# A change to a kernel

A Trainium2 kernel in raw Bass. Each change is traced through the code before it is run; then its result is given, and at the end why.

## The inputs

From the reference program:

~~~python
kernel_name = 'mk_adaln_ffn_d1_seqx_r2_6d2b80'
~~~

The reference program's inputs, by name, type and shape:

~~~text
x: float32 [4, 1024, 1024]
cond_2048: float32 [4, 1024]
L0_cond_W_ih: float32 [1024, 3072]
L0_cond_W_hh: float32 [1024, 3072]
L0_cond_b_ih: float32 [3072]
L0_cond_b_hh: float32 [3072]
L0_ffn_ln_gamma: float32 [1024]
L0_ffn_ln_beta: float32 [1024]
L0_ffn_spline_bases: float32 [64, 16, 16]
L0_ffn_spline_slopes: float32 [64, 16, 16]
L0_ffn_output_scale: float32 [64]
~~~

## The kernel

This version passes the check below. Parts that the changes do not touch are left out, as marked.

~~~python
import concourse.bass as bass
from concourse import mybir
from contextlib import ExitStack
F32 = mybir.dt.float32
F16 = mybir.dt.float16
BF16 = mybir.dt.bfloat16
I32 = mybir.dt.int32
ALU = mybir.AluOpType
ACT = mybir.ActivationFunctionType
AX = mybir.AxisListType
BATCH, SEQ, D = 4, 1024, 1024
P = 128
KB = D // P
CHUNKS = 16
LEN = SEQ // CHUNKS
TOKENS = BATCH * SEQ
SETS = 2
COLS = CHUNKS // SETS * BATCH
QUARTERS = P // COLS
QF = D // QUARTERS
# ... lines 21 to 26 stand in the diff
WARM = WARM_HEADS + WARM_FULL
# ... lines 28 to 33 stand in the diff
DIFF_TILE = DIFF_FROM // 2
EARLY = DIFF_TILE - 4
ENDS_TILES = ((0, EARLY), (EARLY, TILES - 2), (TILES - 2, TILES))
ENDS_STEPS = 15
ENDS_MOST = max(b - a for a, b in ENDS_TILES)
NT = 64
SLICE = D // NT
# ... lines 41 to 46 stand in the diff
BW = TOKENS // NBLK
TB = BW // P
CW = 512
CBLOCKS = 3 * D // CW
# ... lines 51 to 55 left out
def input_product(nc, ctx, t, W_ih, W_hh, b_ih, b_hh, xT, gi_dram, slopes, gamma, beta, gamma_t, beta_t,
                  out_scale, sign_dram, x_rows, hs_dram):
    def sb(name, shape, dt=F32):
        return ctx.enter_context(nc.sbuf_tensor(name, shape, dt))
    def sem(name):
        return ctx.enter_context(nc.semaphore(name))
    w_hi, w_lo = t["w_hi"], t["w_lo"]
# ... lines 63 to 83 left out
    rows_begun = sem("rows_begun")
# ... lines 85 to 88 left out
    with nc.Block() as block:
        @block.sync
        def _(sp):
# ... lines 92 to 94 left out
                    sp.wait_ge(w_lo_ready, j - 1)
                sp.dma_start(wstage[:, j % 2], w_piece(src.rearrange("(k p) n -> p k n", p=P), m)).then_inc(w_loaded[j % 2], 16)
            def load_x(n, k):
# ... lines 98 to 105 stand in the diff
            load_x(0, 2 * KX)
            load_x(0, 3 * KX)
            load_w(2, W_ih, 2)
            load_w(3, W_ih, 3)
            sp.dma_start(bias_row[:].rearrange("p q f -> p (q f)"), b_ih.broadcast_to([P, 3 * D])).then_inc(bias_loaded, 16)
            for q in range(QUARTERS):
                sp.dma_start(bias_h[:, q], b_hh[:, q * QW:q * QW + RZ].broadcast_to([P, RZ])).then_inc(bias_loaded, 16)
            for m in range(4, PIECES):
                load_w(m, W_ih, m)
            for q in range(QUARTERS):
                sp.dma_start(t["bias_hn"][q * COLS:(q + 1) * COLS, :],
                             b_hh[:, q * QW + RZ:(q + 1) * QW].broadcast_to([COLS, QF])).then_inc(rows_loaded, 16)
            sp.dma_start(slope_rows[:].rearrange("t j g -> t (j g)"), slopes[:]).then_inc(slopes_loaded, 16)
            sp.dma_start(t["gamma_s"][:], gamma.broadcast_to([P, D])).then_inc(rows_loaded, 16)
            sp.dma_start(t["beta_s"][:], beta.broadcast_to([P, D])).then_inc(rows_loaded, 16)
# ... lines 121 to 125 left out
            sp.sem_inc(wait_carrier, 1)
# ... lines 127 to 134 left out
            with sp.Fori(1, NBLK - 1) as n:
                sp.wait_ge(x_hi_ready, n * XPARTS + XPARTS)
                sp.sem_inc(wait_carrier, 1)
                sp.wait_ge(x_lo_ready, n * XPARTS + XPARTS)
                sp.sem_inc(wait_carrier, 1)
# ... lines 140 to 145 left out
            sp.wait_ge(rows_begun, (NBLK - 1) * 16)
        def split_w_hi(act, j, m):
            act.wait_ge(w_loaded[j % 2], 16 * (j // 2 + 1))
            nc.scalar.activation(w_piece(w_hi, m), wstage[:, j % 2], ACT.Copy, scale=W_SCALE).then_inc(w_hi_ready, 1)
        def split_x_hi(act, n, buf, k):
            act.wait_ge(x_loaded[k // KX], n * 16 + 16)
            nc.scalar.activation(x_hi[:, buf, k:k + KX], xstage[:, k:k + KX], ACT.Copy, scale=S_SCALE).then_inc(x_hi_ready, 1)
        def store_gi(act, n, e):
            cb, tb = divmod(e, TB)
            act.wait_ge(acc_free, n * ACCS + (BANKS + e + 1))
            act.dma_start(gi_dram[bass.ds(n * BW + tb * P, P), cb * CW:(cb + 1) * CW], out_stage[:, tb]).then_inc(gi_stored[tb], 16)
        @block.scalar
        def _(act):
# ... lines 159 to 170 left out
            with act.Fori(1, NBLK - 1, 2) as n:
                for u in range(2):
                    for e in range(ACCS):
                        if e == 8:
                            act.wait_ge(acc_ready, (n + u) * ACCS)
                            act.sem_inc(wait_carrier, 1)
# ... lines 177 to 204 left out
        def _(dve):
# ... lines 206 to 223 left out
            nc.vector.tensor_tensor(t["beta_s"][:], t["beta_s"][:], sign_b[:], ALU.mult).then_inc(rows_ready, 1)
# ... lines 225 to 240 left out
        def _(pe):
            def products(u, e, ks):
                cb, tb = divmod(e, TB)
                for k in ks:
                    hi, lo = x_hi[:, u, k, tb * P:(tb + 1) * P], x_lo[:, u, k, tb * P:(tb + 1) * P]
# ... lines 246 to 250 left out
            def whole(n, u, e):
                pe.wait_ge(acc_free, n * ACCS + (e + 1))
                products(u, e, range(KB)).then_inc(acc_ready, 1)
# ... lines 254 to 282 left out
def recurrence(nc, ctx, t, h0, gi_dram, sums_dram, states_dram, hs_dram, x_rows, y_rows, tables):
    def sb(name, shape, dt=F32):
        return ctx.enter_context(nc.sbuf_tensor(name, shape, dt))
    def pb(name, shape, dt=F32):
        return ctx.enter_context(nc.psum_tensor(name, shape, dt))
    def sem(name):
        return ctx.enter_context(nc.semaphore(name))
    def set_sems(name):
        return [sem(f"{name}_{'ab'[s]}") for s in range(SETS)]
    def slot_sems(name):
        return [[sem(f"{name}_{'ab'[s]}{u}") for u in range(2)] for s in range(SETS)]
# ... lines 294 to 302 stand in the diff
    not_z = sb("not_z", [P, SETS, QF])
    rn = sb("rn", [P, SETS, QF])
    n_sum = sb("n_sum", [P, SETS, QF])
    n_act = sb("n_act", [P, SETS, QF])
    z_old = sb("z_old", [P, SETS, QF])
# ... lines 308 to 317 left out
    h_tok = sb("h_tok", [P, D])
# ... lines 319 to 335 left out
    row_now = sb("row_now", [P, 1], I32)
    affine_left = sb("affine_left", [NT, 2, 2 * SLICE])
# ... lines 338 to 344 stand in the diff
    rz_bank = [pb(f"rz_bank{s}", [P, 512]) for s in range(SETS)]
    n_bank = [pb(f"n_bank{s}", [P, 512]) for s in range(SETS)]
# ... lines 347 to 361 stand in the diff
                         "pass_judged", "first_judged"))
    y_begun, y_added, h_tok_loaded, sum_ready, mean_ready, square_ready, var_ready, rstd_ready, shift_ready = (
        sem(n) for n in ("y_begun", "y_added", "h_tok_loaded", "sum_ready", "mean_ready", "square_ready", "var_ready",
# ... lines 365 to 372 left out
    FULL, HEADS, KEPT, DIFFS, LAST = range(5)
    def pair_of(p, i):
        return p * TILES + i + WARM // 2
    def steps_to(it, u):
        return it * 2 + (u + 1)
    def from_diffs(it):
# ... lines 379 to 384 stand in the diff
        body(0, True)
        eng.wait_ge(pass_judged, 1)
        eng.sem_inc(wait_carrier, 1)
        with eng.If(eng.value_load(flag[0:1, 0:1], min_val=0, max_val=P) > 0):
            with eng.Fori(1, CHUNKS + 1) as p:
                with eng.If(eng.value_load(flag[0:1, 0:1], min_val=0, max_val=P) > 0):
                    body(p, False)
                    eng.wait_ge(pass_judged, p + 1)
                    eng.sem_inc(wait_carrier, 1)
    with nc.Block() as block:
        def pe_products(s, w, state, first, closing):
            for bank, a, b in ((rz_bank[s], 0, RZ), (n_bank[s], RZ, QW)):
                for j in range(JB):
                    for q in range(QUARTERS):
                        last = nc.tensor.matmul(bank[q * COLS:(q + 1) * COLS, 0:b - a], state[:, s, j], w[:, j, q * QW + a:q * QW + b],
                                                start=first and j == 0, stop=closing and j == JB - 1, skip_group_check=True)
                if closing:
                    last.then_inc((rz_done if a == 0 else n_done)[s], 1)
# ... lines 403 to 408 stand in the diff
                    pe_products(s, w_lo, hi, False, False)
# ... lines 410 to 416 stand in the diff
                if after[s]:
                    after[s]()
        def pe_turn(pe, T):
            pe.wait_ge(hit_ready, T)
            pe.sem_inc(wait_carrier, 1)
            nc.tensor.transpose(hit_bank[0:NT, 0:P], hit[:], t["ident"][:]).then_inc(hit_turned, 1)
        def pe_affine(pe, p, batch):
            a, b = ENDS_TILES[batch]
            pe.wait_ge(hit_t_ready, p * TILES + b)
            pe.sem_inc(wait_carrier, 1)
# ... lines 427 to 431 left out
        def _(pe):
            pe.sem_inc(hit_turned, 1)
# ... lines 434 to 439 left out
            def one_pass(p, first):
# ... lines 441 to 462 left out
                nc.tensor.matmul(misc_bank[:, 64:65], t["ones"][:], gap_over[:], start=True, stop=True)\
                  .then_inc(gap_summed, 1)
                pe_turn(pe, T)
                pe_affine(pe, p, 2)
# ... lines 467 to 475 stand in the diff
            nc.scalar.activation(n_act[:, s], n_sum[:, s], ACT.Tanh).then_inc(n_ready[s], 1)
            if after_tanh:
                after_tanh()
# ... lines 479 to 484 stand in the diff
            nc.scalar.activation(state_out[:, s], flat(h_turned[:, s]), ACT.Copy, scale=S_SCALE).then_inc(state_out_ready[s], 1)
        def act_diff(act, it, u, s):
            act.wait_ge(hi_ready[s], steps_to(it, u) + 2)
            nc.scalar.activation(rz[:, s, 0:QF], flat(hi[:, s]), ACT.Square,
                                 accum_out=diff_norm2[:, s, bass.ds(from_diffs(it) + (u + 1), 1)]).then_inc(diff_seen[s], 1)
        def act_sum(act, T):
            act.wait_ge(h_tok_loaded, T * 16)
            nc.scalar.activation(xhat[:], h_tok[:], ACT.Copy, accum_out=row_sum[:]).then_inc(sum_ready, 1)
        def act_squares(act, T):
            act.wait_ge(sum_ready, T)
            nc.scalar.activation(neg_mean[:], row_sum[:], ACT.Copy, scale=-1.0 / D).then_inc(mean_ready, 1)
            act.wait_ge(mean_ready, T)
            nc.scalar.activation(xhat[:], h_tok[:], ACT.Square, bias=neg_mean[:], accum_out=square_sum[:]).then_inc(square_ready, 1)
# ... lines 498 to 509 left out
        def _(act):
            for s in range(SETS):
                act.sem_inc(hi_ready[s], 1)
            with act.Fori(0, WARM_HEADS // 2) as it:
                for u in range(2):
                    for s in range(SETS):
                        act_step(act, it, u, s, 0, HEADS)
            for s in range(SETS):
                act_keep(act, WARM_HEADS // 2 - 1, 1, s)
# ... lines 519 to 525 stand in the diff
                for s in range(SETS):
                    act.wait_ge(turned[s], steps_to(pair_of(p, -1), 1) + turns)
                    nc.scalar.activation(hi[:, s], h_turned[:, s], ACT.Copy, scale=S_SCALE).then_inc(hi_ready[s], 1)
# ... lines 529 to 531 left out
                def tile(i, modes, routed):
# ... lines 533 to 542 left out
                    act_step(act, it, 1, 1, turns, modes[1], after_gates=(lambda: act_hit(act, T - 1, i - 2)) if routed else None,
                             after_tanh=lambda: act_normalise(act, T, i - 1))
# ... lines 545 to 560 left out
                act_hit(act, T, TILES - 1)
            passes(act, one_pass)
# ... lines 563 to 595 stand in the diff
                dve.wait_ge(state_out_ready[s], it * 2 + (u + 1 - WARM_HEADS))
            nc.vector.transpose(flat(h_turned[:, s]), h_new).then_inc(turned[s], 1)
            if mode in (DIFFS, LAST):
                dve.wait_ge(turned[s], n + (seeds - 1))
                dve.wait_ge(warm_state_loaded[s][u], from_diffs(it) * 8 + 16 * (1 + u))
                if mode == DIFFS:
                    dve.wait_ge(diff_seen[s], from_diffs(it) + (u + 1))
                nc.vector.scalar_tensor_tensor(out=flat(hi[:, s]), in0=flat(h_turned[:, s]), scalar=S_SCALE, in1=warm_state[:, s, u],
# ... lines 604 to 609 stand in the diff
                                           op0=ALU.mult, op1=ALU.subtract).then_inc(lo_ready[s], 1)
        def dve_signed(dve, T):
            dve.wait_ge(xhat_ready, T)
            nc.vector.tensor_tensor(signed[:], xhat[:], t["gamma_s"][:], ALU.mult).then_inc(scaled_ready, 1)
            dve.wait_ge(scaled_ready, T)
            nc.vector.tensor_tensor(signed[:], signed[:], t["beta_s"][:], ALU.add).then_inc(signed_ready, 1)
        def dve_route(dve, T):
# ... lines 617 to 636 left out
            nc.vector.scalar_tensor_tensor(out=hit_ids[:], in0=keys[:], scalar=best[:], in1=t["tile_ids"][:],
                                           op0=ALU.is_equal, op1=ALU.mult, accum_out=tile_id[:]).then_inc(tile_id_ready, 1)
        def dve_ends(dve, p, batch, part):
# ... lines 640 to 647 left out
            def of_experts(ap):
                return ap.rearrange("p (i o) -> p i o", o=1).broadcast_to([P, n, NT])
            scaled, records = normal[:, 0:n], t["records"][:, a:b]
            low, high = tok_ends[:, 0, 0:n], tok_ends[:, 1, 0:n]
            hit_ends, by_expert = ends_hit[:, 0:n], ends_hit[:, 0:n].rearrange("p i t -> p t i")
# ... lines 653 to 658 stand in the diff
                dve.sem_inc(wait_carrier, 1)
                step(3, nc.vector.tensor_tensor(scaled, scaled, affine[:, a:b, 0:SLICE], ALU.mult))
                step(4, nc.vector.tensor_tensor(records, scaled, affine[:, a:b, SLICE:2 * SLICE], ALU.add))
# ... lines 662 to 671 left out
            else:
                step(13, nc.vector.tensor_tensor(hit_ends, hit_ends, miss[:, 0:n], ALU.subtract))
                step(14, nc.vector.tensor_reduce(batch_ends[:, 1], by_expert, AX.X, ALU.max))
                step(15, nc.vector.tensor_tensor(t["ends"][:, 1], batch_ends[:, 1], t["ends"][:, 1] if batch else batch_ends[:, 1], ALU.max))
        @block.vector
# ... lines 677 to 683 stand in the diff
                        dve_step(dve, it, u, s, 1, HEADS)
            for s in range(SETS):
                dve_low(dve, s, WARM_HEADS + 1)
                dve.sem_inc(lo_ready[s], WARM_HEADS)
# ... lines 688 to 692 left out
            def begin(p, first):
                last = steps_to(pair_of(p, -1), 1)
                for s in range(SETS):
# ... lines 696 to 704 stand in the diff
                    dve.wait_ge(start_shifted, 64)
                for s in range(SETS):
# ... lines 707 to 712 left out
            def one_pass(p, first):
# ... lines 714 to 734 left out
                if first:
                    tile(DIFF_TILE - 2, (FULL, FULL), True, 0)
                    tile(DIFF_TILE - 1, (FULL, LAST), True, 2)
                    with dve.Fori(DIFF_TILE, TILES) as i:
# ... lines 739 to 744 stand in the diff
                    dve.wait_ge(h_ready[s], last)
                nc.vector.tensor_copy(next_start[:, 1], h[:, 0, 1]).then_inc(start_step, 1)
                dve_route(dve, T - 1)
                if not first:
# ... lines 749 to 753 left out
                nc.vector.tensor_tensor(gap_all[:], next_start[:], h_start[:], ALU.subtract).then_inc(gap_step, 1)
# ... lines 755 to 757 left out
                if first:
                    for s in range(SETS):
                        dve.wait_ge(diff_seen[s], WARM_FULL + 1)
                    nc.vector.tensor_scalar(gap_beyond[:], gap[:], TOLERANCE, None, ALU.is_gt).then_inc(first_judged, 1)
                    nc.vector.tensor_tensor(diff_both[:], diff_norm2[:, 0], diff_norm2[:, 1], ALU.add).then_inc(first_judged, 1)
# ... lines 763 to 779 left out
        def pool_scale(pool, T, tile):
            pool.wait_ge(square_ready, T)
            pool.sem_inc(wait_carrier, 1)
            nc.gpsimd.tensor_scalar(var_eps[:], square_sum[:], 1.0 / D, LN_EPS, ALU.mult, ALU.add).then_inc(var_ready, 1)
            pool.wait_ge(var_ready, T)
            nc.gpsimd.tensor_tensor(rstd[:, one(tile)], var_eps[:], t["neg_half"][:], ALU.pow).then_inc(rstd_ready, 1)
            pool.wait_ge(rstd_ready, T)
            nc.gpsimd.tensor_tensor(shift[:, one(tile)], neg_mean[:], rstd[:, one(tile)], ALU.mult).then_inc(shift_ready, 1)
        def pool_add(pool, T, tile):
# ... lines 789 to 795 stand in the diff
            pool.wait_ge(row_known, T * 2 - 1)
            pool.sem_inc(wait_carrier, 1)
            nc.gpsimd.tensor_copy(row_now[:], row_f[:]).then_inc(row_known, 1)
            nc.gpsimd.tensor_copy(t["row_i"][:, one(tile)], row_f[:])
            nc.gpsimd.tensor_copy(hits[:, one(tile)].rearrange("p o t -> p (o t)"), hit[:]).then_inc(hit_kept, 1)
            pool.wait_ge(row_known, T * 2)
# ... lines 802 to 808 stand in the diff
            pool.sem_inc(wait_carrier, 1)
            nc.gpsimd.tensor_copy(t["picks"][:, one(tile)].rearrange("p o j -> p (o j)"), pick_now[:]).then_inc(pick_kept, 1)
        @block.gpsimd
# ... lines 812 to 822 stand in the diff
                ins.then_inc(split_step, 1)
                pool.wait_ge(split_step, done[0])
# ... lines 825 to 847 left out
            passes(pool, one_pass)
        def gi_rows(pos, s, q, a, b):
# ... lines 850 to 873 stand in the diff
        def store_h(sp, it, tile, s, u):
# ... lines 875 to 893 stand in the diff
            for q in range(QUARTERS):
# ... lines 895 to 902 stand in the diff
                sp.sem_inc(sums_stored[s], 16)
                sp.sem_inc(state_stored[s], 16)
# ... lines 905 to 907 left out
            sp.dma_start(curves, tables[:]).then_inc(curves_loaded, 16)
            for q in range(QUARTERS):
                sp.dma_start(next_start[q * COLS:q * COLS + BATCH, 0], h0[q]).then_inc(h0_loaded, 16)
# ... lines 911 to 915 left out
            for s in range(SETS):
                store_state(sp, WARM_HEADS // 2 - 1, s, 1)
            with sp.Fori(WARM_HEADS // 2, WARM // 2 - 1) as it:
# ... lines 919 to 925 stand in the diff
                for u in range(2):
# ... lines 927 to 933 stand in the diff
                if first:
                    shift_starts(sp, WARM // 2 - 1)
                begin_y(sp, 0)
                if first:
                    for s in range(SETS):
                        sp.wait_ge(sums_stored[s], (WARM_FULL + 1) * 16)
                        sp.wait_ge(state_stored[s], (WARM_FULL + 2) * 16)
                    for s in range(SETS):
                        load_state(sp, DIFF_FROM - 1, s, 1)
                def steps(i, after):
# ... lines 944 to 952 left out
                def next_diffs(i):
                    def load(s, u):
                        load_sums(sp, i * 2 + (2 + u), s, u)
                        sp.wait_ge(hi_ready[s], steps_to(pair_of(0, i), u) + 2)
                        sp.sem_inc(wait_carrier, 1)
                        load_state(sp, i * 2 + (2 + u), s, u)
                    return load
                def rows(i, load):
# ... lines 961 to 975 left out
                sp.wait_ge(y_added, p * (TILES * 16) + TILES * 16)
                sp.sem_inc(wait_carrier, 1)
            passes(sp, one_pass)
def spline(nc, ctx, t, y_slices):
    def sb(name, shape, dt=F32):
        return ctx.enter_context(nc.sbuf_tensor(name, shape, dt))
    def sem(name):
        return ctx.enter_context(nc.semaphore(name))
    rows, hits_t, curve_parts, row_i, records = t["rows"], t["hits_t"], t["curve_parts"], t["row_i"], t["records"]
# ... lines 985 to 1005 left out
    GROUPS, at = [], 0
    while at < TILES:
        GROUPS.append((at, min(at + (3 if len(GROUPS) % 2 else 4), TILES)))
        at = GROUPS[-1][1]
# ... lines 1010 to 1016 left out
    def curves_of(g):
        a, b = GROUPS[g]
        first = 4 * (g % 2)
        return curve_bank[:, first:first + b - a].rearrange("p i (j c g) -> p (i j) c g", c=2, g=GRID)
    with nc.Block() as block:
# ... lines 1022 to 1049 left out
        def _(dve):
# ... lines 1051 to 1058 left out
            split_exactly(nc.vector, dve, [row_parts[:, i] for i in range(3)], [row_left[:, i] for i in range(2)],
                          rows[:, ROW_SCALE:ROW], step).then_inc(rows_split, 1)
            def wide(ap):
                return ap.rearrange("p (i o) -> p i o", o=1).broadcast_to([P, ap.shape[1], SLICE])
            def cells(n):
                a, b = CELLS[n]
                s = slice(a, b)
                scale, tile_id, low, high = (per_tok[:, s, f] for f in range(4))
# ... lines 1067 to 1086 left out
            def choose(g):
# ... lines 1088 to 1095 left out
                base, slope = (curve[:, :, c, 0].rearrange("p (i j) -> p i j", j=SLICE) for c in range(2))
                step(nc.vector.tensor_tensor(rise[:, s], slope, local[:, s], ALU.mult))
                nc.vector.tensor_tensor(value[:, s], base, rise[:, s], ALU.add).then_inc(curve_used, 1)
                dve.wait_ge(curve_used, g + 1)
                nc.vector.tensor_tensor(delta[:, s], value[:, s], wide(per_tok[:, s, 0]), ALU.mult).then_inc(delta_ready, 1)
# ... lines 1101 to 1106 left out
        def _(pool):
            for g, (a, b) in enumerate(GROUPS):
                pool.wait_ge(delta_ready, g + 1)
                for i in range(a, b):
                    pool.indirect_dma_start(out=y_slices[:], out_offset=bass.IndirectOffsetOnAxis(ap=row_i[:, i:i + 1], axis=0),
                                            in_=delta[:, i], in_offset=None, compute_op=ALU.add).then_inc(added, 16)
            pool.wait_ge(added, 16 * TILES)
def constants(nc, t):
    made = t["const_made"]
    with nc.Block() as block:
        @block.gpsimd
        def _(pool):
            nc.gpsimd.memset(t["ident"][:], 0.0).then_inc(made, 1)
# ... lines 1120 to 1140 stand in the diff
            "w_hi": ([P, KB, 3 * D], F16), "w_lo": ([P, KB, 3 * D], F16),
# ... lines 1142 to 1148 stand in the diff
        t = {n: ctx.enter_context(nc.sbuf_tensor(n, s, d)) for n, (s, d) in shapes.items()}
        t["const_made"] = ctx.enter_context(nc.semaphore("const_made"))
        constants(nc, t)
        with ExitStack() as phase:
# ... lines 1153 to 1157 left out
        t["row_i"] = ctx.enter_context(nc.sbuf_tensor("row_i", [P, TILES], I32))
        t["affine_parts"] = ctx.enter_context(nc.sbuf_tensor("affine_parts", [NT, 3, 2 * SLICE], BF16))
        t["hits"] = ctx.enter_context(nc.sbuf_tensor("hits", [P, TILES, NT], BF16))
        t["records"] = ctx.enter_context(nc.sbuf_tensor("records", [P, TILES, SLICE], F32))
        t["ends"] = ctx.enter_context(nc.sbuf_tensor("ends", [P, 2, NT], F32))
        t["hits_t"] = ctx.enter_context(nc.sbuf_tensor("hits_t", [NT, TILES, P], BF16))
# ... lines 1164 to 1172 stand in the diff
    import concourse.bacc as bacc
    from concourse.bass_utils import run_bass_kernel_spmd
    def lay(a):
        return np.ascontiguousarray(a)
    def by_quarter(a):
        a = np.asarray(a)
        return a.reshape(-1, 3, QUARTERS, QF).transpose(0, 2, 1, 3).reshape(-1, 3 * D)
    x = np.asarray(x)
    steps = x.reshape(BATCH, CHUNKS // SETS, SETS, TILES, 2, D)
# ... lines 1182 to 1188 stand in the diff
        "gamma": lay(np.asarray(L0_ffn_ln_gamma).reshape(1, D)), "beta": lay(np.asarray(L0_ffn_ln_beta).reshape(1, D)),
        "gamma_t": lay(np.asarray(L0_ffn_ln_gamma).reshape(NT, SLICE)),
        "beta_t": lay(np.asarray(L0_ffn_ln_beta).reshape(NT, SLICE)),
        "slopes": lay(np.asarray(L0_ffn_spline_slopes).reshape(NT, SLICE * GRID)),
        "tables": lay(np.stack([np.asarray(L0_ffn_spline_bases).reshape(NT, SLICE, GRID),
                                np.asarray(L0_ffn_spline_slopes).reshape(NT, SLICE, GRID)], axis=2).reshape(NT, -1)),
        "out_scale": lay(np.asarray(L0_ffn_output_scale).reshape(NT, 1)),
# ... lines 1196 to 1203 stand in the diff
~~~

## The check

Each version is built for the chip and then run in the instruction-level simulator with its race detector on. The run must end, and the outputs must be finite and agree with the reference within bounds. A version can fail by a data race, a semaphore race, a deadlock, NaN or inf, wrong values, a read of memory that it has not written, or a refusal by the build. The simulator fills memory that was never written with NaN and refuses most reads of bytes that still belong to an earlier tile. The race detector takes semaphore waits and drains, with what follows from them, as order. Queue order serves between TensorE's matmuls and transposes, except in the row-tile case below; on another engine it does not order a compute instruction's write after an earlier compute instruction's read, whatever the distance. It also counts as data races, when nothing orders them, two engines on one PSUM bank and 32-partition quadrant, reads included; two matmuls from different row tiles of one tiling mode into one bank and quadrant; and two Pool instructions in which different Q7 cores both read or both write the same 16 partitions, the cores being counted from each operand's start partition. A wait on an engine's compute instruction covers its earlier compute instructions. Most reads of SBUF or PSUM bytes last written under another tensor's name are refused, padding included.

## Change 1, to the kernel above

~~~diff
--- before.py
+++ after.py
@@ -21,6 +21,7 @@
 JB = QF // COLS
 QW = 3 * QF
 RZ = 2 * QF
+RECORD = QW + QF
 POS = SETS * COLS
 WARM_HEADS = 24
 WARM_FULL = 20
@@ -28,6 +29,7 @@
 TILES = LEN // 2
 W_SCALE, S_SCALE = 1024.0, 256.0
 UNSCALE = 1.0 / (W_SCALE * S_SCALE)
+SUM_SCALE = 16.0
 TOLERANCE = 2.0 ** -20
 DIFF_BOUND = 2.0 ** -8
 DIFF_FROM = LEN - WARM_FULL
@@ -41,6 +43,7 @@
 GRID = 16
 PER_CLUSTER = 8
 CLUSTERS = NT // PER_CLUSTER
+QSLICES = QF // SLICE
 LN_EPS = 1e-5
 BIG = 1e30
 NBLK = 8
@@ -98,8 +101,8 @@
                 sp.dma_start(xstage[:, k:k + KX], xT.rearrange("(k p) n -> p k n", p=P)[:, k:k + KX, bass.ds(n * BW, BW)])\
                   .then_inc(x_loaded[k // KX], 16)
             def begin_rows(i, count):
-                sp.dma_start(hs_dram[bass.ds(i, count)].rearrange("i p f -> (i p) f"),
-                             x_rows[bass.ds(i, count)].rearrange("i p f -> (i p) f")).then_inc(rows_begun, 16)
+                sp.dma_start(hs_dram[bass.ds(i, count)].rearrange("i q p f -> (i q p) f"),
+                             x_rows[bass.ds(i, count)].rearrange("i q p f -> (i q p) f")).then_inc(rows_begun, 16)
             for j in range(2):
                 load_w(j, W_ih, j)
                 load_x(0, j * KX)
@@ -294,9 +297,10 @@
     w_hi, w_lo, h, hi, flag = t["w_hi"], t["w_lo"], t["h"], t["hi"], t["flag"]
     lo = sb("lo", [P, SETS, JB, COLS], F16)
     h_turned = sb("h_turned", [P, SETS, JB, COLS])
-    gi = sb("gi", [P, SETS, 2, QW])
-    gi_n = sb("gi_n", [P, SETS, 2, QF])
+    gi = sb("gi", [P, SETS, 2, RECORD])
     sums = sb("sums", [P, SETS, QW])
+    saved = sb("saved", [P, SETS, 2, QW], F16)
+    saved_in = [[gi[:, s, u, 0:QW].bitcast(F16).rearrange("p (a f) -> p a f", a=2) for u in range(2)] for s in range(SETS)]
     warm_state = sb("warm_state", [P, SETS, 2, QF])
     state_out = warm_state[:, :, 0]
     rz = sb("rz", [P, SETS, RZ])
@@ -338,7 +342,7 @@
     normal = sb("normal", [P, ENDS_MOST, SLICE])
     tok_ends = sb("tok_ends", [P, 2, ENDS_MOST])
     miss = sb("miss", [P, ENDS_MOST, NT])
-    ends_hit = sb("ends_hit", [P, ENDS_MOST, NT])
+    ends_hit = saved[:].rearrange("p s a f -> p (s a f)").bitcast(F32)[:, 0:ENDS_MOST * NT].rearrange("p (i t) -> p i t", t=NT)
     batch_ends = sb("batch_ends", [P, 2, NT])
     curves, *curves_left = (a[0:NT, 0:2 * SLICE * GRID] for a in (xhat, signed, h_tok))
     rstd, shift, hits, hits_t = t["rstd"], t["shift"], t["hits"], t["hits_t"]
@@ -347,15 +351,15 @@
     hit_bank = pb("hit_bank", [P, 512])
     misc_bank = pb("misc_bank", [P, 512])
     affine = pb("affine", [P, TILES, 2 * SLICE])
-    gi_loaded, gi_n_loaded, warm_state_loaded, h_stored = (
-        slot_sems(n) for n in ("gi_loaded", "gi_n_loaded", "warm_state_loaded", "h_stored"))
+    gi_loaded, warm_state_loaded, h_stored = (slot_sems(n) for n in ("gi_loaded", "warm_state_loaded", "h_stored"))
     rz_done, n_done = set_sems("rz_done"), set_sems("n_done")
     rz_sum_ready, hn_ready, rn_ready, n_sum_ready, z_old_ready, new_n_ready, h_ready, turned = (
         set_sems(n) for n in ("rz_sum_ready", "hn_ready", "rn_ready", "n_sum_ready", "z_old_ready", "new_n_ready", "h_ready", "turned"))
     rz_ready, not_z_ready, n_ready, hi_ready, lo_ready = (
         set_sems(n) for n in ("rz_ready", "not_z_ready", "n_ready", "hi_ready", "lo_ready"))
-    sums_stored, state_out_ready, state_stored, diff_seen = (
-        set_sems(n) for n in ("sums_stored", "state_out_ready", "state_stored", "diff_seen"))
+    saved_hi_ready, saved_lo_ready = set_sems("saved_hi_ready"), set_sems("saved_lo_ready")
+    sums_stored, gi_kept, state_out_ready, state_stored, diff_seen = (
+        set_sems(n) for n in ("sums_stored", "gi_kept", "state_out_ready", "state_stored", "diff_seen"))
     curves_loaded, split_step = sem("curves_loaded"), sem("split_step")
     h0_loaded, start_shifted, start_step, gap_step, gap_ready, gap_summed, pass_judged, first_judged = (
         sem(n) for n in ("h0_loaded", "start_shifted", "start_step", "gap_step", "gap_ready", "gap_summed",
@@ -379,6 +383,8 @@
         return it * 2 - pair_of(0, DIFF_TILE) * 2
     def one(i):
         return slice(i, i + 1) if isinstance(i, int) else bass.ds(i, 1)
+    def whole(rows, tile):
+        return rows[one(tile)].rearrange("o q p f -> (o q p) f")
     def flat(ap):
         return ap.rearrange("p j f -> p (j f)")
     def passes(eng, body):
@@ -403,6 +409,17 @@
         def pe_step(pe, it, u, seeds, mode=FULL):
             for s in range(SETS):
                 before = it * 2 + (u + seeds)
+                if mode == DIFFS:
+                    pe.wait_ge(gi_loaded[s][u], it * 64 + 64)
+                    pe.sem_inc(wait_carrier, 1)
+                    pe.wait_ge(not_z_ready[s], it * 2 + u)
+                    pe.sem_inc(wait_carrier, 1)
+                    pe.wait_ge(rn_ready[s], it * 2 + u)
+                    pe.sem_inc(wait_carrier, 1)
+                    for bank, a, b in ((rz_bank[s], 0, RZ), (n_bank[s], RZ, QW)):
+                        for part in range(2):
+                            nc.tensor.matmul(bank[:, 0:b - a], t["ident_sum"][:], saved_in[s][u][:, part, a:b],
+                                             start=part == 0, stop=False, skip_group_check=True)
                 pe.wait_ge(hi_ready[s], before)
                 if mode == FULL:
                     pe_products(s, w_hi, hi, True, False)
@@ -410,7 +427,7 @@
                     pe.wait_ge(lo_ready[s], before)
                     pe_products(s, w_hi, lo, False, True)
                 else:
-                    pe_products(s, w_hi, hi, True, True)
+                    pe_products(s, w_hi, hi, mode == HEADS, True)
                 yield s
         def pe_run(pe, it, u, seeds, mode=FULL, after=(None, None)):
             for s in pe_step(pe, it, u, seeds, mode):
@@ -467,9 +484,14 @@
             passes(pe, one_pass)
         def act_step(act, it, u, s, turns, mode=FULL, after_gates=None, after_tanh=None):
             n = steps_to(it, u)
-            act.wait_ge(rz_sum_ready[s], n)
-            nc.scalar.activation(rz[:, s], sums[:, s, 0:RZ], ACT.Sigmoid).then_inc(rz_ready[s], 1)
-            nc.scalar.activation(not_z[:, s], sums[:, s, QF:RZ], ACT.Sigmoid, scale=-1.0).then_inc(not_z_ready[s], 1)
+            if mode == DIFFS:
+                act.wait_ge(rz_done[s], n)
+                nc.scalar.activation(rz[:, s], rz_bank[s][:], ACT.Sigmoid, scale=UNSCALE).then_inc(rz_ready[s], 1)
+                nc.scalar.activation(not_z[:, s], rz_bank[s][:, QF:RZ], ACT.Sigmoid, scale=-UNSCALE).then_inc(not_z_ready[s], 1)
+            else:
+                act.wait_ge(rz_sum_ready[s], n)
+                nc.scalar.activation(rz[:, s], sums[:, s, 0:RZ], ACT.Sigmoid).then_inc(rz_ready[s], 1)
+                nc.scalar.activation(not_z[:, s], sums[:, s, QF:RZ], ACT.Sigmoid, scale=-1.0).then_inc(not_z_ready[s], 1)
             if after_gates:
                 after_gates()
             act.wait_ge(n_sum_ready[s], n)
@@ -479,6 +501,10 @@
             if mode not in (DIFFS, LAST):
                 act.wait_ge(turned[s], n + turns)
                 nc.scalar.activation(hi[:, s], h_turned[:, s], ACT.Copy, scale=S_SCALE).then_inc(hi_ready[s], 1)
+        def act_save(act, it, u, s):
+            act.wait_ge(hn_ready[s], steps_to(it, u))
+            act.wait_ge(sums_stored[s], it * 32 + (u * 16 + 16 - WARM_HEADS * 16))
+            nc.scalar.activation(saved[:, s, 0], sums[:, s], ACT.Copy, scale=SUM_SCALE).then_inc(saved_hi_ready[s], 1)
         def act_keep(act, it, u, s):
             act.wait_ge(turned[s], steps_to(it, u))
             act.wait_ge(state_stored[s], it * 32 + (u * 16 + 32 - WARM_HEADS * 16))
@@ -519,7 +545,7 @@
             with act.Fori(WARM_HEADS // 2, WARM // 2) as it:
                 for u in range(2):
                     for s in range(SETS):
-                        act_step(act, it, u, s, 0)
+                        act_step(act, it, u, s, 0, after_tanh=lambda: act_save(act, it, u, s))
                         act_keep(act, it, u, s)
             def one_pass(p, first):
                 turns = p + 1
@@ -563,33 +589,35 @@
         def dve_step(dve, it, u, s, seeds, mode=FULL):
             n = steps_to(it, u)
             h_old, h_new = h[:, s, 1 - u], h[:, s, u]
-            dve.wait_ge(rz_done[s], n)
-            dve.wait_ge(gi_loaded[s][u], it * 64 + 64)
-            if mode == KEPT:
-                dve.wait_ge(sums_stored[s], it * 32 + (u * 16 + 16 - WARM_HEADS * 16))
-            nc.vector.scalar_tensor_tensor(out=sums[:, s, 0:RZ], in0=rz_bank[s][:], scalar=UNSCALE, in1=gi[:, s, u, 0:RZ],
-                                           op0=ALU.mult, op1=ALU.add).then_inc(rz_sum_ready[s], 1)
-            dve.wait_ge(n_done[s], n)
-            nc.vector.scalar_tensor_tensor(out=sums[:, s, RZ:QW], in0=n_bank[s][:, 0:QF], scalar=UNSCALE,
-                                           in1=gi[:, s, u, RZ:QW] if mode == DIFFS else t["bias_hn"][:],
-                                           op0=ALU.mult, op1=ALU.add).then_inc(hn_ready[s], 1)
-            dve.wait_ge(rz_ready[s], n)
-            dve.wait_ge(hn_ready[s], n)
-            nc.vector.tensor_tensor(rn[:, s], sums[:, s, RZ:QW], rz[:, s, 0:QF], ALU.mult).then_inc(rn_ready[s], 1)
+            if mode == DIFFS:
+                dve.wait_ge(n_done[s], n)
+                dve.wait_ge(rz_ready[s], n)
+                nc.vector.scalar_tensor_tensor(out=rn[:, s], in0=n_bank[s][:, 0:QF], scalar=UNSCALE, in1=rz[:, s, 0:QF],
+                                               op0=ALU.mult, op1=ALU.mult).then_inc(rn_ready[s], 1)
+            else:
+                dve.wait_ge(rz_done[s], n)
+                dve.wait_ge(gi_loaded[s][u], it * 64 + 64)
+                nc.vector.scalar_tensor_tensor(out=sums[:, s, 0:RZ], in0=rz_bank[s][:], scalar=UNSCALE, in1=gi[:, s, u, 0:RZ],
+                                               op0=ALU.mult, op1=ALU.add).then_inc(rz_sum_ready[s], 1)
+                dve.wait_ge(n_done[s], n)
+                nc.vector.scalar_tensor_tensor(out=sums[:, s, RZ:QW], in0=n_bank[s][:, 0:QF], scalar=UNSCALE, in1=t["bias_hn"][:],
+                                               op0=ALU.mult, op1=ALU.add).then_inc(hn_ready[s], 1)
+                dve.wait_ge(rz_ready[s], n)
+                dve.wait_ge(hn_ready[s], n)
+                nc.vector.tensor_tensor(rn[:, s], sums[:, s, RZ:QW], rz[:, s, 0:QF], ALU.mult).then_inc(rn_ready[s], 1)
             dve.wait_ge(rn_ready[s], n)
             if mode == DIFFS:
-                dve.wait_ge(gi_n_loaded[s][u], from_diffs(it) * 32 + 64)
-            nc.vector.tensor_tensor(n_sum[:, s], rn[:, s], gi_n[:, s, u] if mode == DIFFS else gi[:, s, u, RZ:QW], ALU.add)\
+                dve.wait_ge(gi_loaded[s][u], it * 64 + 64)
+            nc.vector.tensor_tensor(n_sum[:, s], rn[:, s], gi[:, s, u, QW:RECORD] if mode == DIFFS else gi[:, s, u, RZ:QW], ALU.add)\
               .then_inc(n_sum_ready[s], 1)
-            if mode != HEADS:
-                nc.vector.tensor_tensor(z_old[:, s], rz[:, s, QF:RZ], h_old, ALU.mult).then_inc(z_old_ready[s], 1)
+            nc.vector.tensor_tensor(z_old[:, s], rz[:, s, QF:RZ], h_old, ALU.mult).then_inc(z_old_ready[s], 1)
             dve.wait_ge(not_z_ready[s], n)
             dve.wait_ge(n_ready[s], n)
             nc.vector.tensor_tensor(new_n[:, s], not_z[:, s], n_act[:, s], ALU.mult).then_inc(new_n_ready[s], 1)
             dve.wait_ge(z_old_ready[s], n)
             dve.wait_ge(new_n_ready[s], n)
             if mode not in (HEADS, KEPT):
-                dve.wait_ge(h_stored[s][u], it * 64 + (64 - pair_of(0, 0) * 64))
+                dve.wait_ge(h_stored[s][u], it * 16 + (16 - pair_of(0, 0) * 16))
             nc.vector.tensor_tensor(h_new, new_n[:, s], z_old[:, s], ALU.add).then_inc(h_ready[s], 1)
             dve.wait_ge(h_ready[s], n)
             if mode == KEPT:
@@ -604,6 +632,10 @@
                                                op0=ALU.mult, op1=ALU.subtract).then_inc(hi_ready[s], 1)
             elif mode != HEADS:
                 dve_low(dve, s, n + seeds)
+            if mode == KEPT:
+                dve.wait_ge(saved_hi_ready[s], it * 2 + (u + 1 - WARM_HEADS))
+                nc.vector.scalar_tensor_tensor(out=saved[:, s, 1], in0=sums[:, s], scalar=SUM_SCALE, in1=saved[:, s, 0],
+                                               op0=ALU.mult, op1=ALU.subtract).then_inc(saved_lo_ready[s], 1)
         def dve_low(dve, s, n):
             dve.wait_ge(hi_ready[s], n)
             nc.vector.scalar_tensor_tensor(out=lo[:, s], in0=h_turned[:, s], scalar=S_SCALE, in1=hi[:, s],
@@ -653,6 +685,8 @@
             if part == 0:
                 dve.wait_ge(pick_kept, p * TILES + (b + 1))
                 dve.sem_inc(wait_carrier, 1)
+                for s in range(SETS):
+                    dve.wait_ge(sums_stored[s], (WARM_FULL + 1) * 16)
                 step(1, nc.vector.tensor_tensor(scaled, t["picks"][:, a:b], of_slice(rstd[:, a:b]), ALU.mult))
                 step(2, nc.vector.tensor_tensor(scaled, scaled, of_slice(shift[:, a:b]), ALU.add))
                 dve.wait_ge(affine_ready, p * len(ENDS_TILES) + (batch + 1))
@@ -677,7 +711,7 @@
         def _(dve):
             for s in range(SETS):
                 for u in range(2):
-                    dve.sem_inc(h_stored[s][u], 64)
+                    dve.sem_inc(h_stored[s][u], 16)
             with dve.Fori(0, WARM_HEADS // 2) as it:
                 for u in range(2):
                     for s in range(SETS):
@@ -696,9 +730,8 @@
                     dve.wait_ge(lo_ready[s], last + (p + 1))
                     if first:
                         dve.wait_ge(state_out_ready[s], WARM_FULL + 1)
-                        dve.wait_ge(sums_stored[s], WARM_FULL * 16 + 16)
                     else:
-                        dve.wait_ge(h_stored[s][1], p * (TILES * 64) + 64)
+                        dve.wait_ge(h_stored[s][1], p * (TILES * 16) + 16)
                 if first:
                     nc.vector.tensor_copy(next_start[:, 1], h[:, 0, 1]).then_inc(start_step, 1)
                     dve.wait_ge(start_step, 1)
@@ -739,6 +772,8 @@
                         tile(i, (DIFFS, DIFFS), True)
                     for s in range(SETS):
                         dve.sem_inc(lo_ready[s], WARM_FULL + 1)
+                        dve.sem_inc(rz_sum_ready[s], WARM_FULL)
+                        dve.sem_inc(hn_ready[s], WARM_FULL)
                 T = p * TILES + TILES
                 last = steps_to(pair_of(p, TILES - 1), 1)
                 for s in range(SETS):
@@ -789,7 +824,8 @@
             pool.wait_ge(h_tok_loaded, T * 16)
             pool.wait_ge(y_begun, T * 16)
             pool.sem_inc(wait_carrier, 1)
-            pool.dma_start(y_rows[one(tile)].rearrange("o p f -> p (o f)"), h_tok[:], accum_op=ALU.add).then_inc(y_added, 16)
+            pool.dma_start(whole(y_rows, tile), whole(hs_dram, tile), accum_op=ALU.add, max_dma_last_dim=4096)\
+              .then_inc(y_added, 16)
         def pool_keep(pool, T, tile):
             pool.wait_ge(tile_id_ready, T)
             nc.gpsimd.tensor_tensor(row_f[:], tile_id[:], t["token_row"][:, one(tile)], ALU.add).then_inc(row_known, 1)
@@ -802,7 +838,7 @@
             pool.wait_ge(pick_kept, T)
             pool.sem_inc(wait_carrier, 1)
             pool.indirect_dma_start(out=pick_now[:], out_offset=None,
-                                    in_=hs_dram.rearrange("i p (t j) -> (i p t) j", j=SLICE),
+                                    in_=hs_dram.rearrange("i q p (k j) -> (i q p k) j", j=SLICE),
                                     in_offset=bass.IndirectOffsetOnAxis(ap=row_now[:, 0:1], axis=0)).then_inc(picked, 16)
         def pool_pick(pool, T, tile):
             pool.wait_ge(picked, T * 16)
@@ -812,11 +848,6 @@
         def _(pool):
             pool.sem_inc(hit_kept, 1)
             pool.sem_inc(pick_kept, 1)
-            with pool.Fori(0, WARM_HEADS // 2) as it:
-                for u in range(2):
-                    for s in range(SETS):
-                        pool.wait_ge(rz_ready[s], steps_to(it, u))
-                        nc.gpsimd.tensor_tensor(z_old[:, s], rz[:, s, QF:RZ], h[:, s, 1 - u], ALU.mult).then_inc(z_old_ready[s], 1)
             done = [0]
             def step(ins):
                 done[0] += 1
@@ -850,24 +881,27 @@
             return gi_dram[bass.ds(pos * POS + s * COLS, COLS), q * QW + a:q * QW + b]
         def load_gi(sp, pos, s, u):
             for q in range(QUARTERS):
-                sp.dma_start(gi[q * COLS:(q + 1) * COLS, s, u], gi_rows(pos, s, q, 0, QW)).then_inc(gi_loaded[s][u], 16)
-        def gi_used(sp, it, s, u):
+                sp.dma_start(gi[q * COLS:(q + 1) * COLS, s, u, 0:QW], gi_rows(pos, s, q, 0, QW)).then_inc(gi_loaded[s][u], 16)
+        def gi_used(sp, it, s, u, kept=False):
+            if kept:
+                sp.wait_ge(gi_kept[s], it * 32 + (u * 16 + 16 - WARM_HEADS * 16))
+                sp.sem_inc(wait_carrier, 1)
             sp.wait_ge(n_sum_ready[s], steps_to(it, u))
             sp.sem_inc(wait_carrier, 1)
         def store_sums(sp, it, s, u):
-            sp.wait_ge(hn_ready[s], steps_to(it, u))
+            record = sums_dram[bass.ds(it * 2 + (u - WARM_HEADS), 1), s].rearrange("o p f -> p (o f)")
+            sp.dma_start(record[:, QW:RECORD], gi[:, s, u, RZ:QW]).then_inc(gi_kept[s], 16)
+            sp.wait_ge(saved_lo_ready[s], it * 2 + (u + 1 - WARM_HEADS))
             sp.sem_inc(wait_carrier, 1)
-            sp.dma_start(sums_dram[bass.ds(it * 2 + (u - WARM_HEADS), 1), s].rearrange("o p f -> p (o f)"), sums[:, s])\
-              .then_inc(sums_stored[s], 16)
+            sp.dma_start(record[:, 0:QW], saved[:, s].rearrange("p a f -> p (a f)").bitcast(F32)).then_inc(sums_stored[s], 16)
         def store_state(sp, it, s, u):
             sp.wait_ge(state_out_ready[s], it * 2 + (u + 2 - WARM_HEADS))
             sp.sem_inc(wait_carrier, 1)
             sp.dma_start(states_dram[bass.ds(it * 2 + (u + 1 - WARM_HEADS), 1), s].rearrange("o p f -> p (o f)"), state_out[:, s])\
               .then_inc(state_stored[s], 16)
         def load_sums(sp, pos, s, u):
-            sp.dma_start(gi[:, s, u], sums_dram[bass.ds(pos - DIFF_FROM, 1), s].rearrange("o p f -> p (o f)")).then_inc(gi_loaded[s][u], 64)
-            for q in range(QUARTERS):
-                sp.dma_start(gi_n[q * COLS:(q + 1) * COLS, s, u], gi_rows(pos, s, q, RZ, QW)).then_inc(gi_n_loaded[s][u], 16)
+            sp.dma_start(gi[:, s, u], sums_dram[bass.ds(pos - DIFF_FROM, 1), s].rearrange("o p f -> p (o f)"))\
+              .then_inc(gi_loaded[s][u], 64)
         def load_state(sp, pos, s, u):
             sp.dma_start(warm_state[:, s, u], states_dram[bass.ds(pos - (DIFF_FROM - 1), 1), s].rearrange("o p f -> p (o f)"))\
               .then_inc(warm_state_loaded[s][u], 16)
@@ -875,19 +909,19 @@
             sp.wait_ge(h_ready[s], steps_to(it, u))
             sp.sem_inc(wait_carrier, 1)
             at = (u * SETS + s) * COLS
-            for q in range(QUARTERS):
-                sp.dma_start(hs_dram[bass.ds(tile, 1), at:at + COLS, q * QF:(q + 1) * QF].rearrange("o t f -> t (o f)"),
-                             h[q * COLS:(q + 1) * COLS, s, u]).then_inc(h_stored[s][u], 16)
+            sp.dma_start(hs_dram[bass.ds(tile, 1), :, at:at + COLS].rearrange("o q t f -> (o q) t f"), h[:, s, u])\
+              .then_inc(h_stored[s][u], 16)
         def load_h_tok(sp, T, tile):
             for s in range(SETS):
                 for u in range(2):
-                    sp.wait_ge(h_stored[s][u], T * 64 + 64)
+                    sp.wait_ge(h_stored[s][u], T * 16 + 16)
                     sp.sem_inc(wait_carrier, 1)
             sp.wait_ge(y_added, T * 16 - 16)
             sp.sem_inc(wait_carrier, 1)
             sp.wait_ge(xhat_ready, T - 1)
             sp.sem_inc(wait_carrier, 1)
-            sp.dma_start(h_tok[:], hs_dram[bass.ds(tile, 1)].rearrange("o p f -> p (o f)")).then_inc(h_tok_loaded, 16)
+            sp.dma_start(h_tok[:].rearrange("p (q f) -> p q f", q=QUARTERS), hs_dram[bass.ds(tile, 1)].rearrange("o q p f -> p (o q) f"))\
+              .then_inc(h_tok_loaded, 16)
         def shift_starts(sp, it):
             sp.wait_ge(h_ready[1], steps_to(it, 1))
             sp.sem_inc(wait_carrier, 1)
@@ -895,8 +929,7 @@
                 sp.dma_start(next_start[q * COLS + BATCH:(q + 1) * COLS, 0], h[q * COLS:(q + 1) * COLS - BATCH, 1, 1])\
                   .then_inc(start_shifted, 16)
         def begin_y(sp, tile):
-            sp.dma_start(y_rows[one(tile)].rearrange("o p f -> (o p) f"), x_rows[one(tile)].rearrange("o p f -> (o p) f"))\
-              .then_inc(y_begun, 16)
+            sp.dma_start(whole(y_rows, tile), whole(x_rows, tile)).then_inc(y_begun, 16)
         @block.sync
         def _(sp):
             for s in range(SETS):
@@ -919,7 +952,7 @@
                 for u in range(2):
                     for s in range(SETS):
                         store_sums(sp, it, s, u)
-                        gi_used(sp, it, s, u)
+                        gi_used(sp, it, s, u, True)
                         load_gi(sp, it * 2 + (LEN - WARM + 2 + u), s, u)
                         store_state(sp, it, s, u)
             def one_pass(p, first):
@@ -927,7 +960,7 @@
                     for s in range(SETS):
                         if first:
                             store_sums(sp, WARM // 2 - 1, s, u)
-                        gi_used(sp, pair_of(p, -1), s, u)
+                        gi_used(sp, pair_of(p, -1), s, u, first)
                         load_gi(sp, u, s, u)
                         if first:
                             store_state(sp, WARM // 2 - 1, s, u)
@@ -1120,21 +1153,25 @@
             pool.wait_ge(made, 1)
             nc.gpsimd.affine_select(out=t["ident"][:], in_=t["ident"][:], compare_op=ALU.not_equal, fill=1.0, base=0,
                                     pattern=[[-1, P]], channel_multiplier=1)
+            nc.gpsimd.memset(t["ident_sum"][:], 0.0).then_inc(made, 1)
+            pool.wait_ge(made, 2)
+            nc.gpsimd.affine_select(out=t["ident_sum"][:], in_=t["ident_sum"][:], compare_op=ALU.not_equal,
+                                    fill=W_SCALE * S_SCALE / SUM_SCALE, base=0, pattern=[[-1, P]], channel_multiplier=1)
             nc.gpsimd.memset(t["ones"][:], 1.0)
             nc.gpsimd.memset(t["neg_half"][:], -0.5)
             nc.gpsimd.iota(t["tile_ramp"][:], pattern=[[-1, CLUSTERS], [-PER_CLUSTER, PER_CLUSTER]], base=TILE_UNIT - 1, channel_multiplier=0,
                            allow_small_or_imprecise_dtypes=True)
-            nc.gpsimd.iota(t["tile_ids"][:], pattern=[[1, NT]], base=0, channel_multiplier=0,
+            nc.gpsimd.iota(t["tile_ids"][:], pattern=[[P * QSLICES, QUARTERS], [1, QSLICES]], base=0, channel_multiplier=0,
                            allow_small_or_imprecise_dtypes=True)
-            nc.gpsimd.iota(t["token_row"][:], pattern=[[P * NT, TILES]], base=0, channel_multiplier=NT,
+            nc.gpsimd.iota(t["token_row"][:], pattern=[[P * NT, TILES]], base=0, channel_multiplier=QSLICES,
                            allow_small_or_imprecise_dtypes=True)
             nc.gpsimd.iota(t["rows"][:, ROW_ID:ROW_ID + 1], pattern=[[0, 1]], base=0, channel_multiplier=1,
                            allow_small_or_imprecise_dtypes=True)
 def program(nc, xT, x_rows, h0, W_ih, W_hh, b_ih, b_hh, gamma, beta, gamma_t, beta_t, slopes, tables, out_scale, y):
     gi_dram = nc.dram_tensor("gi_scratch", [TOKENS, 3 * D], F32, kind="Internal").ap()
-    sums_dram = nc.dram_tensor("sums_scratch", [WARM_FULL, SETS, P, QW], F32, kind="Internal").ap()
+    sums_dram = nc.dram_tensor("sums_scratch", [WARM_FULL, SETS, P, RECORD], F32, kind="Internal").ap()
     states_dram = nc.dram_tensor("states_scratch", [WARM_FULL + 1, SETS, P, QF], F32, kind="Internal").ap()
-    hs_dram = nc.dram_tensor("hs_scratch", [TILES, P, D], F32, kind="Internal").ap()
+    hs_dram = nc.dram_tensor("hs_scratch", [TILES, QUARTERS, P, QF], F32, kind="Internal").ap()
     sign_dram = nc.dram_tensor("sign_scratch", [NT, SLICE], F32, kind="Internal").ap()
     with ExitStack() as ctx:
         shapes = {
@@ -1142,7 +1179,7 @@
             "h": ([P, SETS, 2, QF], F32), "hi": ([P, SETS, JB, COLS], F16),
             "flag": ([1, 1], I32), "bias_hn": ([P, QF], F32),
             "gamma_s": ([P, D], F32), "beta_s": ([P, D], F32),
-            "ident": ([P, P], F32), "ones": ([P, P], F32), "neg_half": ([P, 1], F32),
+            "ident": ([P, P], F32), "ident_sum": ([P, P], F16), "ones": ([P, P], F32), "neg_half": ([P, 1], F32),
             "tile_ramp": ([P, NT], F32), "tile_ids": ([P, NT], F32),
             "token_row": ([P, TILES], F32), "rows": ([NT, ROW], F32),
         }
@@ -1164,9 +1201,9 @@
         t["curve_parts"] = ctx.enter_context(nc.sbuf_tensor("curve_parts", [NT, 3, 2 * SLICE * GRID], BF16))
         with ExitStack() as phase:
             recurrence(nc, phase, t, h0, gi_dram, sums_dram, states_dram, hs_dram, x_rows,
-                       y.rearrange("(i p) f -> i p f", p=P), tables)
+                       y, tables)
         with ExitStack() as phase:
-            spline(nc, phase, t, y.rearrange("r (t j) -> (r t) j", j=SLICE))
+            spline(nc, phase, t, y.rearrange("i q p (k j) -> (i q p k) j", j=SLICE))
 def kernel(x, cond_2048, L0_cond_W_ih, L0_cond_W_hh, L0_cond_b_ih, L0_cond_b_hh, L0_ffn_ln_gamma, L0_ffn_ln_beta,
            L0_ffn_spline_bases, L0_ffn_spline_slopes, L0_ffn_output_scale):
     import numpy as np
@@ -1182,7 +1219,8 @@
     w_hh = by_quarter(L0_cond_W_hh).reshape(QUARTERS, JB, COLS, 3 * D).transpose(1, 0, 2, 3).reshape(D, 3 * D)
     arrays = {
         "xT": lay(steps.transpose(5, 3, 4, 2, 1, 0).reshape(D, TOKENS)),
-        "x_rows": lay(steps.transpose(3, 4, 2, 1, 0, 5).reshape(TILES, P, D)),
+        "x_rows": lay(steps.reshape(BATCH, CHUNKS // SETS, SETS, TILES, 2, QUARTERS, QF)
+                      .transpose(3, 5, 4, 2, 1, 0, 6).reshape(TILES, QUARTERS, P, QF)),
         "h0": lay(np.asarray(cond_2048).reshape(BATCH, QUARTERS, QF).transpose(1, 0, 2)),
         "W_ih": lay(by_quarter(L0_cond_W_ih)), "W_hh": lay(w_hh),
         "b_ih": lay(by_quarter(L0_cond_b_ih)), "b_hh": lay(by_quarter(L0_cond_b_hh)),
@@ -1196,8 +1234,8 @@
     }
     nc = bacc.Bacc("TRN2", target_bir_lowering=False, num_devices=1)
     args = [nc.dram_tensor(f"in_{n}", a.shape, mybir.dt.from_np(a.dtype), kind="ExternalInput").ap() for n, a in arrays.items()]
-    y = nc.dram_tensor("y", (TOKENS, D), F32, kind="ExternalOutput").ap()
+    y = nc.dram_tensor("y", (TILES, QUARTERS, P, QF), F32, kind="ExternalOutput").ap()
     program(nc, *args, y)
     got = run_bass_kernel_spmd(nc, [{f"in_{n}": a for n, a in arrays.items()}], core_ids=[0]).results[0]["y"]
-    got = np.asarray(got).reshape(TILES, 2, SETS, CHUNKS // SETS, BATCH, D)
-    return lay(got.transpose(4, 3, 2, 0, 1, 5).reshape(BATCH, SEQ, D))
+    got = np.asarray(got).reshape(TILES, QUARTERS, 2, SETS, CHUNKS // SETS, BATCH, QF)
+    return lay(got.transpose(5, 4, 3, 0, 2, 1, 6).reshape(BATCH, SEQ, D))
~~~

### Trace

**Step 1. Hunks in order.**
- Constants: RECORD = QW+QF, SUM_SCALE = 16, QSLICES. With COLS = 32 and QUARTERS = 4: QF = 256, JB = 8, RZ = 512, QW = 768, RECORD = 1024, QSLICES = 16.
- `begin_rows`: row tensors become four-dimensional.
- Buffers: `gi` grows to RECORD and `gi_n` goes. `saved` (F16) and the view `saved_in` arrive. `ends_hit` becomes a view of `saved`.
- Semaphores: `gi_n_loaded` goes; `saved_hi_ready`, `saved_lo_ready`, `gi_kept` arrive.
- PE: in DIFFS, the saved sums enter `rz_bank` and `n_bank` by identity matmuls.
- ACT: DIFFS gates read PSUM; `act_save` is new.
- DVE: DIFFS skips `sums`; `z_old` for HEADS moves here from Pool; KEPT writes `saved[:, s, 1]`; h_stored counts go from 64 to 16; `sem_inc`s are added after the DIFFS loop.
- Pool: `y_rows` accumulates from `hs_dram`; the gather layout changes; the z_old loop goes.
- SP: `store_sums` is split into two DMAs, `gi_used` takes `kept`, `load_sums` is one DMA, and the h stores and loads are reshaped.
- Constants and host: `ident_sum`, iota patterns, DRAM shapes, output layout.

**Step 2. PE DIFFS seed.** Is the accumulation sound? The first identity matmul has `start=part == 0` over all 128 partitions, so it clears the bits of all four quadrants. The later products have `start` false (`mode == HEADS` is false) and add. Fill 262144/16 = 16384 fits F16, and 16384·16 = 262144 is undone by UNSCALE. `saved_in` views 768 fp32 words as 1536 halves, [2, 768], as `saved[:, s]` was laid out. The bank is free: `not_z_ready` ≥ it*2+u follows the last ACT read of `rz_bank`, and `rn_ready` follows the last DVE read of `n_bank`. In the preceding LAST step those two semaphores still follow the `sums` reads. `gi_loaded` ≥ it*64+64 covers the record. Sound.

**Step 3. DIFFS counts.** DIFF_FROM = 64−20 = 44, so tiles 22 to 31 give 20 steps. `dve.sem_inc(rz_sum_ready[s], WARM_FULL)` and the `hn_ready` line restore exactly 20. The `diff` of `gi_n` waits leaves no reader of the removed semaphore in printed code.

**Step 4. z_old on DVE.** The line now follows `rz_ready` (waited) and the previous step's `h_ready`, which covers its old reader. One increment per step remains, and the removed Pool loop was the only other producer. The count is unchanged.

**Step 5. `saved` and `sums` in KEPT.** Does the DVE overwrite `sums` too early? ACT reads it in `act_save`; DVE waits `saved_hi_ready` before leaving the step. DVE's own read by the `saved[:, s, 1]` instruction needs a wait before the next write for that s. The step of the other set comes between, and its `dve.wait_ge(hn_ready[s], n)` is on a later DVE instruction, which covers the earlier read. The write of `saved[:, s, 0]` waits `sums_stored`: at it = 12, u = 0 the value is 384+16−384 = 16, met by SP's initial 16; at u = 1 it is 32, the first store. Closed for both.

**Step 6. `store_sums`.** The old code waited `hn_ready` before its DMA. The new code begins with

`sp.dma_start(record[:, QW:RECORD], gi[:, s, u, RZ:QW]).then_inc(gi_kept[s], 16)`

and only then waits `saved_lo_ready`. Who guarantees that `gi[:, s, u]` has been loaded when that DMA reads it? The writer is `load_gi`, also issued on SP, with completion in `gi_loaded[s][u]`. SP never waits on that semaphore in the printed loop. DVE does, inside `dve_step`, so an indirect order must be sought.

The loop body is entirely printed: `store_sums`, `gi_used(..., True)`, `load_gi`, `store_state`, over u and s. Take slot s = 0, u = 0.
- it = 12: `load_gi` issues the load for the step at it = 13, raising `gi_loaded[0][0]` to 13*64+64 = 896 when landed.
- SP then runs `store_state(12, 0, 0)`, the group for s = 1, u = 0, and both groups for u = 1. The latest waits are `saved_lo_ready[1]` ≥ 2, `gi_kept[1]` ≥ 32, `n_sum_ready[1]` ≥ 26 and, last, `state_out_ready[1]` ≥ 12*2+1+2−24 = 3. All belong to steps at it = 12.
- it = 13: `store_sums(13, 0, 0)` issues the gi-to-record DMA at once.

The only other engine wait for 896 is DVE's `dve.wait_ge(gi_loaded[s][u], it * 64 + 64)` at it = 13, s = 0. It comes after every DVE instruction that the listed waits rest on. `state_out_ready[1]` = 3 comes from ACT's `act_keep`, needing `turned[1]` of it = 12, u = 1, issued before that DVE step. None of the waits that SP has observed is on `gi_loaded` itself.

**Step 7. Other trips of the same DMA.** For s = 0, u = 1 at it = 13, SP has last waited on steps at it = 13, u = 0; the loading of slot u = 1 is consumed by a later DVE step. At the middle trip it = 16 the DVE wait is for 16*64+64 = 1088. The final pair goes through `one_pass`, `store_sums(sp, WARM // 2 - 1, s, u)`, at it = 21, again with no SP wait on `gi_loaded`.

Could the queue save it? The Trainium skill's DMA page says that two DMAs through one engine and queue are not ordered for a read after a write, and that the completion semaphore is the order available. The check's text likewise gives queue order between TensorE's matmuls and transposes, and none to this pair. The load writes `gi[q*COLS:(q+1)*COLS, 0, 0, 0:768]` and the store reads columns 512 to 768 of the same partitions: overlapping SBUF bytes, write and read, not ordered by the queue.

**Step 8. Remaining places.**
- `gi_kept` counts: it = 12, u = 0 gives 16, u = 1 gives 32, one store each per set. The reload is therefore ordered after the store; only the earlier direction is open.
- `ends_hit`: 18*64 = 1152 fp32 words against 1536 in `saved`, same tensor name, after `sums_stored` ≥ 21*16.
- Gather rows: q·2048 + p·16 + k + i·8192 matches `tile_ids`, `token_row` and the `(i q p k)` order; `y` uses it too.
- `pool_add` reads `hs_dram` after `h_tok_loaded`, which follows the four `h_stored` waits at T*16+16, with 16 given initially.
- `load_sums` adds 64 in one DMA, matching `it * 64 + 64`.

**Step 9. Weighing.** One fault stands: the DMA copying the n-part of `gi` into the record has lost its order after `load_gi`. It arises in the warm KEPT loop, without depending on unseen lines in that loop. The load was issued nearly a whole pair earlier and usually has landed, so values may look right; a detector counting only waits reports the pair all the same. The forecast is a data race on `gi`.

Verdict before the run: it fails with a data race (chance of passing: 6 in 100).

### Result

The version failed with a data race.

~~~text
RaceCondition: Single-core race (core 0)
READ(gi) without proper synchronization with prior op WRITE(gi) that updates gi_loaded_a0 to 784, but this READ only waited on gi_loaded_a0 >= 768. Both are SDMA packets (numbered per (queue, engine) ring, over the whole run, in the order their producers registered them): prior is packets on HWDGE queue of SP (qSPDynamicHW) engines 0,1,2,3,4,5,6,7,8,9,10,11,12,13,14,15 (#301 on engine 0); current is packets on HWDGE queue of SP (qSPDynamicHW) engines 0,1,2,3,4,5,6,7,8,9,10,11,12,13,14,15 (#319 on engine 0): the two DMAs spray these bytes over their engines differently (or the simulator does no [cut]
Prior Instruction I-13350 :  SP DMACopy out=[dt.float32@gi_set:[[4096, 32], [1, 768]], R64[SP_bcreg0_lo:SP_bcreg0_hi]] in=[dt.float32@gi_scratch_set:R[SP_tmp_13348][[3072, 32], [1, 768]], R64[SP_bcreg0_lo:SP_bcreg0_hi]] queue=qSPDynamicHW mode=Copy oob_is_err=True cce_op=AluOpType.bypass single_packet=False ant_dge_precooked=True  update:S[gi_loaded_a0]+=16
Current Instruction I-13465 :  SP DMACopy out=[dt.float32@sums_scratch_set:R[SP_tmp_13463][[1024, 128], [1, 256]], R64[SP_bcreg1_lo:SP_bcreg1_hi]] in=[dt.float32@gi_set+512:[[4096, 128], [1, 256]], R64[SP_bcreg1_lo:SP_bcreg1_hi]] queue=qSPDynamicHW mode=Copy oob_is_err=True cce_op=AluOpType.bypass single_packet=False ant_dge_precooked=True  update:S[gi_kept_a]+=16
~~~

## Trying a fix

Step 6 found this. The prior write, updating gi_loaded_a0 to 784, is the first quarter load for it = 12, whose four finish at 832; the gi_kept_a read is covered only to 768. A direct SP wait for 832 keeps the early copy; the message is cut.

~~~diff
--- before.py
+++ after.py
@@ -891,4 +891,6 @@
         def store_sums(sp, it, s, u):
             record = sums_dram[bass.ds(it * 2 + (u - WARM_HEADS), 1), s].rearrange("o p f -> p (o f)")
+            sp.wait_ge(gi_loaded[s][u], it * 64 + 64)
+            sp.sem_inc(wait_carrier, 1)
             sp.dma_start(record[:, QW:RECORD], gi[:, s, u, RZ:QW]).then_inc(gi_kept[s], 16)
             sp.wait_ge(saved_lo_ready[s], it * 2 + (u + 1 - WARM_HEADS))
~~~

The wait counts all four loads of the slot, from 832 at it = 12 to 1408 at it = 21, and the helper serves both callers. Those loads are issued one pair earlier and the next ones only after the wait, so neither a deadlock nor a semaphore race should follow. `gi_kept` still guards the reload. The remaining risk is a second fault among the change's PSUM seeds, saved halves or left-out lines. Chance of passing: 83 in 100.

The patched version passed the check.

The run confirms that the added wait orders the copy after the slot's loads and that the check finds no further fault; the patched version was not run on a chip. The patch cures the fault and keeps the copy ahead of the `saved_lo_ready` wait. That the loads for it = 12 are issued one pair earlier rests on left-out lines. Issuing the copy after the `saved_lo_ready` wait would also order it, through DVE's own `gi_loaded` wait, but would give up that early start.

## Why change 1 failed

The deciding rule comes from the Trainium skill's DMA page: two DMAs on one engine or queue are not ordered for a read after a write, and the completion semaphore orders them. Before the change, the single DMA of `store_sums` read `sums`, not gi, and followed `hn_ready`, which DVE raises after its own `gi_loaded` wait. So a chip could store stale columns into the record; how often is not known.

The trace in hindsight. Before the copy at it = 12, s = 0, u = 0 SP waits on nothing that implies the load landed, and that decides it; Step 7 closed the queue-order escape. Step 6 worked the pair at it = 13, which SP's waits for the full `gi_kept[1]` counts of later DMAs on its queue order, while the message names the trip before. The load of that first trip is not in the printed warm loop; it likely stands in an earlier, left-out part. The result bears out Step 7: SP's queue did not order the read. For the other places in Steps 2 to 5 and 8, the passing patched version shows only that the check accepts them.

To carry over. When a change makes a DMA read an SBUF buffer that earlier DMAs fill, check that the issuing engine itself, or something it has waited on, waits for their full completion count, or for that of a later DMA on the same queue that increments on every SDMA engine they use; another engine's later wait and the shared queue alone do not give that order.
